# A change to a kernel

A Trainium2 kernel in raw Bass. Each change is traced through the code before it is run; then its result is given, and at the end why.

## The inputs

From the reference program:

~~~python
kernel_name = 'mk_metaformer_d1_conv_nhwc1024_r4_d81d26'
~~~

The reference program's inputs, by name, type and shape:

~~~text
x: float32 [1, 64, 32, 256]
L0_conv_pairs: float32 [1, 32, 32, 32]
L0_conv_ln_m_g: float32 [64]
L0_conv_ln_m_b: float32 [64]
L0_conv_ln_p_g: float32 [32]
L0_conv_ln_p_b: float32 [32]
L0_conv_Wq: float32 [64, 64]
L0_conv_Wk: float32 [64, 64]
L0_conv_Wv: float32 [64, 64]
L0_conv_Wg: float32 [64, 64]
L0_conv_bg: float32 [64]
L0_conv_Wb: float32 [32, 8]
L0_conv_Wo: float32 [64, 64]
L0_conv_bo: float32 [64]
L0_ffn_router_w: float32 [256, 8]
L0_ffn_router_b: float32 [8]
L0_ffn_gate_w: float32 [8, 256, 512]
L0_ffn_gate_b: float32 [8, 512]
L0_ffn_up_w: float32 [8, 256, 512]
L0_ffn_up_b: float32 [8, 512]
L0_ffn_down_w: float32 [8, 512, 256]
L0_ffn_down_b: float32 [8, 256]
~~~

## The kernel

This version passes the check below. Parts that the changes do not touch are left out, as marked.

~~~python
import concourse.bass as bass
from concourse import mybir
from contextlib import ExitStack
D_MODEL = 64
N_SEQ = 32
L_COL = 256
HEADS = 8
D_HEAD = D_MODEL // HEADS
P_DIM = 32
EXPERTS = 8
FF = 512
P = 128
N_HALF = N_SEQ // 2
QUADS = N_HALF // 4
L_HALF = L_COL // 2
GROUP = 4
CHUNK = 16
PAIR = 2 * CHUNK
PAIRS = L_COL // PAIR
TOK = CHUNK * N_SEQ
VCOL = D_HEAD + 1
Q_SCALE = float(D_HEAD) ** -0.5
TOKENS = D_MODEL * N_SEQ
TILES = TOKENS // P
TOP_K = 2
SLOTS = P
BLOCKS = (TOKENS * TOP_K + EXPERTS * (SLOTS - 1)) // SLOTS
BODY = (BLOCKS - 3) // 4
W_EXP = 2 * 2 * FF + (FF // P) * L_COL
# ... lines 30 to 32 left out
PIECE = ASSIGN // PIECES
EPS_COL = 1e-6
EPS_TOK = 1e-5
def build(nc, x, pairs, ln_m_g, ln_m_b, ln_p_g, ln_p_b, Wq, Wk, Wv, Wg, bg, Wb, Wo, bo,
          router_w, router_b, gate_w, gate_b, up_w, up_b, down_w, down_b, out):
    fp32, fp16, i32 = mybir.dt.float32, mybir.dt.float16, mybir.dt.int32
    ALU, ACT, AX = mybir.AluOpType, mybir.ActivationFunctionType, mybir.AxisListType
    ctx = ExitStack()
    with ctx:
# ... lines 42 to 45 left out
        x_rows = sb("x_rows", [P, N_HALF, L_COL])
        z_stack = sb("z_stack", [P, L_COL, N_SEQ], fp16)
        w_exp = sb("w_exp", [P, EXPERTS * 2 * W_EXP], fp16)
        w_stage = sb("w_stage", [P, 3, W_PIECE])
        kq = sb("kq", [P, GROUP * TOK + 2 * TOK])
# ... lines 51 to 53 left out
        v_t = sb("v_t", [P, 2, 8 * HEADS * GROUP * VCOL])
        gate = sb("gate", [P, 2, 2 * 4 * D_MODEL])
        g_pre = sb("g_pre", [P, 2 * 4 * D_MODEL])
        att_n = sb("att_n", [P, 4, 2, D_MODEL])
        att_t = sb("att_t", [P, TOK])
# ... lines 59 to 61 left out
        ident = sb("ident", [P, P])
# ... lines 63 to 66 left out
        bias_t = sb("bias_t", [64, 2 * P], fp16)
        pick = sb("pick", [64, P], fp16)
        head_mask = sb("head_mask", [P, GROUP])
        kb_head = sb("kb_head", [P, GROUP])
# ... lines 71 to 73 left out
        small_i = sb("small_i", [P, 2], i32)
        maxes = sb("maxes", [P, 2, 2 * CHUNK])
        rden = sb("rden", [P, 2, 32])
        wo_half2 = sb("wo_half2", [P, 2, D_MODEL])
        center = gate[:, 1, 0:P]
# ... lines 79 to 87 stand in the diff
        q_sb = [kq[:, GROUP * TOK + TOK * i:GROUP * TOK + TOK * (i + 1)] for i in range(2)]
# ... lines 89 to 110 stand in the diff
        pair_sd, pair_r, pair_t = (pair_c[:, 32 + 8 * i:40 + 8 * i] for i in range(3))
        eps_col, eps_tok = pair_c[:, 12:13], pair_c[:, 13:14]
        bn_pair = g_pre[:, 320:368].rearrange("p (j s) -> p j s", s=6)
        bn = g_pre[:, 0:96].rearrange("p (n s) -> p n s", s=6)
        bn2 = g_pre[:, 128:320].rearrange("p (n s) -> p n s", s=12)
        mv = small[:, 0:32].rearrange("p (n s) -> p n s", s=2)
        neg_mean = g_pre[:, 96:112]
# ... lines 118 to 124 stand in the diff
        rw_sb = small[:, 192:208].rearrange("p (c e) -> p c e", c=2)
        rb_row = small[:, 208:216]
# ... lines 127 to 134 stand in the diff
        down_b_all = et_flat
        x_t = [[half[:, TOK * k:TOK * k + TOK] for k in range(4)] for half in (qe_words, se_flat)]
# ... lines 137 to 194 left out
            def step(ins):
                ins.then_inc(signal, 1)
                count[0] += 1
                eng.wait_ge(signal, count[0])
                return count[0]
            return step
# ... lines 201 to 208 stand in the diff
            rden_ready norm_ready gate_ready gate_one gated_ready x1_ready w_hi_done w_hi_pool w_lo_done
# ... lines 210 to 214 left out
        s = {n: sem(n) for n in names}
# ... lines 216 to 234 stand in the diff
                parts = (gate_w[e].rearrange("(c p) i -> p c i", p=P), up_w[e].rearrange("(c p) i -> p c i", p=P),
                         down_w[e].rearrange("(c p) l -> p c l", p=P))
                for k in range(3):
                    if e >= 1:
                        if k < 2:
                            sp.wait_ge(s["w_hi_done"], 2 * (e - 1) + k + 1)
                        sp.wait_ge(s["w_lo_done"], 3 * (e - 1) + k + 1)
                    c = 2 if k < 2 else 4
# ... lines 243 to 263 stand in the diff
                cols = slice(L_HALF * part, L_HALF * (part + 1))
# ... lines 265 to 267 left out
            sp.wait_ge(s["zero_ready"], 1)
            sp.dma_start(out[TOKENS:TOKENS + SLOTS, :], ws_flat[:, 0:L_COL]).then_inc(s["pad_out"], 16)
# ... lines 270 to 293 left out
            for i in range(2):
                sp.wait_ge(s[f"y_landed{i}"], 16 * ((BLOCKS + 1 - i) // 2))
        @block.gpsimd
        def _(pool):
            const = steps(pool, s["const_p"])
            def eye(t):
# ... lines 300 to 305 stand in the diff
                rows = pick[32 * h:32 * h + 32, :].rearrange("p (u n) -> p u n", u=4)
                const(pool.memset(rows, 0.0))
# ... lines 308 to 327 stand in the diff
                pool.wait_ge(s["par_in"], 16 * N_PAR)
                prep(pool.tensor_scalar(w_fold, w_raw, g_col, None, ALU.mult))
            def split_weights():
                prep(pool.tensor_tensor(w_lo[0:64, :], w_fold[0:64, :], w_hi[0:64, :], ALU.subtract))
# ... lines 332 to 344 stand in the diff
            def weights_low(e, pieces):
                for k in pieces:
# ... lines 347 to 349 left out
                    pool.tensor_tensor(lo, w_stage[:, k, :], hi, ALU.subtract).then_inc(s["w_lo_done"], 1)
# ... lines 351 to 359 left out
            def pool_step(j):
# ... lines 361 to 365 left out
                weights_low(j, [1])
# ... lines 367 to 372 stand in the diff
                ins.then_inc(s["route_p"], 1)
# ... lines 374 to 440 left out
        def _(pe):
# ... lines 442 to 445 left out
            def fold_vectors():
                pe.wait_ge(s["par_in"], 16 * N_PAR)
                for h in range(2):
                    for k in range(4):
                        pe.matmul(bank[7][64 * h:64 * h + 64, k:k + 1], w_raw[0:64, 64 * k:64 * k + 64],
                                  b_col[0:64, :], start=True, stop=True)
                pe.wait_ge(s["r_in"], 32)
                for c in range(2):
                    mm = pe.matmul(bank[7][:, 8:16], minus_mean, rw_sb[:, c, :], start=(c == 0), stop=(c == 1))
# ... lines 455 to 513 stand in the diff
            def values(j, z):
                pe.wait_ge(s["q_ready"], j + 1)
                for t in range(8):
                    for w, st in ((w_hi, True), (w_lo, False)):
                        mm = pe.matmul(bank[4][:, D_MODEL * t:D_MODEL * t + D_MODEL],
                                       z[:, P * t:P * t + P], w[:, 128:192], start=st, stop=not st)
                mm.then_inc(s["v_ps"], 1)
            def gates(j, z):
                pe.wait_ge(s["k_ready"], GROUP * (j + 1))
                for w, st in ((w_hi, True), (w_lo, False)):
                    for c in range(2):
                        mm = pe.matmul(bank[5][64 * c:64 * c + 64, :], w[:, 192:256],
                                       z[:, TOK * c:TOK * c + TOK]
                                       .rearrange("p (q u n) -> p u q n", q=4, u=4), start=st, stop=not st)
# ... lines 528 to 534 stand in the diff
                        pe.matmul(bank[2 * c + g], pick[:],
                                  bias_t[:, P * g:P * g + P].unsqueeze(1).broadcast_to([64, 4, P]),
# ... lines 537 to 547 left out
                mm.then_inc(s["s_ps"], 1)
            def attend(j, c, par, first=False):
# ... lines 550 to 556 stand in the diff
                    for q in range(4):
                        mm = pe.matmul(av[32 * q:32 * q + 32, :, h, :],
                                       e_t[:, c, h // 4, P * q + 32 * (h % 4):P * q + 32 * (h % 4) + 32],
                                       v_tile[par][:, 4 * c + q, h, :, :], start=True, stop=True)
                mm.then_inc(s["av_ps"], 1)
# ... lines 562 to 568 left out
            def project_out(j):
                pe.wait_ge(s["gated_ready"], j + 1)
                turned = att_t[:].rearrange("p (u q h n) -> p h q u n", u=4, q=4, h=2)
                for c in range(2):
                    for h in range(2):
                        mm = pe.matmul(bank[7][64 * h:64 * h + 64, 256 * c:256 * c + 256], wo_half2[:, c, :],
                                       turned[:, h], start=True, stop=True)
# ... lines 576 to 605 stand in the diff
                for t in range(4):
                    mm = pe.transpose(bank[k][:, P * t:P * t + P], x_rows[:, 4 * k + t, P * c:P * c + P], ident[:])
                mm.then_inc(s["rt_ps"], 1)
# ... lines 609 to 661 left out
            GU = [[bank[0], bank[1]], [bank[2], bank[3]]]
            XT, HT, YB = bank[4], bank[5], bank[6]
# ... lines 664 to 738 left out
            pe_block(2 * BODY, 1, more=1)
# ... lines 740 to 753 stand in the diff
            act.wait_ge(s["mean_ready"], N_HALF)
# ... lines 755 to 789 stand in the diff
                    act.wait_ge(s["ones_ready"], N_ONES)
# ... lines 791 to 803 left out
            def queries_out(j):
# ... lines 805 to 818 stand in the diff
                act.activation(s_exp[:, c, :, :], s_exp[:, c, :, :], ACT.Exp).then_inc(s["exp_ready"], 1)
            def weights_high(e, k):
                act.wait_ge(s[f"w_in{k}"], 16 * (e + 1))
                act.activation(w_exp[:, bass.ds(e * 2 * W_EXP + k * W_PIECE, W_PIECE)], w_stage[:, k, :],
                               ACT.Copy).then_inc(s["w_hi_done"], 1)
            def act_step(j):
                more = j + 1 < PAIRS
# ... lines 826 to 846 stand in the diff
                act.wait_ge(s["rt_ps"], 4 * c + k + 1)
                act.activation(x_t[c][k], bank[k][:], ACT.Copy).then_inc(s["rt_sb"], 1)
# ... lines 849 to 907 left out
        def _(dve):
            step = steps(dve, s["dve_step"])
            n_v = [0]
            def const(ins):
                ins.then_inc(s["const_v"], 1)
                n_v[0] += 1
            def rsqrt(k, y, v, eps, sd, t, ready):
                dve.wait_ge(s["root_out"], k + 1)
                step(dve.reciprocal(y, sd))
                step(dve.scalar_tensor_tensor(out=t, in0=v, scalar=eps, in1=y, op0=ALU.add, op1=ALU.mult))
                step(dve.scalar_tensor_tensor(out=t, in0=t, scalar=-0.5, in1=y, op0=ALU.mult, op1=ALU.mult))
                last = dve.scalar_tensor_tensor(out=y, in0=t, scalar=1.5, in1=y, op0=ALU.add, op1=ALU.mult)
                if ready:
                    last.then_inc(ready, 1)
                else:
                    step(last)
# ... lines 924 to 926 left out
            const(dve.memset(eps_col, EPS_COL))
            const(dve.memset(eps_tok, EPS_TOK))
# ... lines 929 to 962 stand in the diff
                                     op1=ALU.mult).then_inc(s["negm_ready"], 1)
# ... lines 964 to 1026 stand in the diff
                                  AX.X, ALU.max).then_inc(s["max_ready"], 1)
# ... lines 1028 to 1060 left out
            def add_rows(j):
                dve.wait_ge(s["wo_ps"], j + 1)
                dst = x_rows[:, :, PAIR * j:PAIR * (j + 1)]
                dve.scalar_tensor_tensor(out=dst, in0=bank[7].rearrange("p (l n) -> p n l", l=PAIR),
                                         scalar=bo_col, in1=dst, op0=ALU.add, op1=ALU.add).then_inc(s["x1_ready"], 1)
            def dve_step(j):
                if j >= 1:
# ... lines 1068 to 1085 stand in the diff
            normalise(PAIRS - 1, 0)
            normalise(PAIRS - 1, 1)
            dve.memset(rw_pad, 0.0).then_inc(s["rw_ready"], 1)
            dve.wait_ge(s["rw_ready"], 1)
            dve.tensor_copy(rw_pad[:, :, 0:EXPERTS], rw_sb).then_inc(s["rw_ready"], 1)
# ... lines 1091 to 1254 left out
def kernel(**inputs):
# ... lines 1256 to 1261 left out
    for name in _INS:
        a = _np.ascontiguousarray(inputs[name])
        arrays[f"in_{name}_dram"] = a
        args.append(nc.dram_tensor(f"in_{name}_dram", a.shape, _mybir.dt.from_np(a.dtype), kind="ExternalInput").ap())
    args.append(nc.dram_tensor("out_dram", (TOKENS + SLOTS, L_COL), _mybir.dt.float32, kind="ExternalOutput").ap())
# ... lines 1267 to 1269 left out
~~~

## The check

Each version is built for the chip and then run in the instruction-level simulator with its race detector on. The run must end, and the outputs must be finite and agree with the reference within bounds. A version can fail by a data race, a semaphore race, a deadlock, NaN or inf, wrong values, a read of memory that it has not written, or a refusal by the build. The simulator fills memory that was never written with NaN and refuses most reads of bytes that still belong to an earlier tile. The race detector takes semaphore waits and drains, with what follows from them, as order. Queue order serves between TensorE's matmuls and transposes, except in the row-tile case below; on another engine it does not order a compute instruction's write after an earlier compute instruction's read, whatever the distance. It also counts as data races, when nothing orders them, two engines on one PSUM bank and 32-partition quadrant, reads included; two matmuls from different row tiles of one tiling mode into one bank and quadrant; and two Pool instructions in which different Q7 cores both read or both write the same 16 partitions, the cores being counted from each operand's start partition. A wait on an engine's compute instruction covers its earlier compute instructions. Most reads of SBUF or PSUM bytes last written under another tensor's name are refused, padding included.

## Change 1, to the kernel above

~~~diff
--- before.py
+++ after.py
@@ -79,9 +79,8 @@
         before = k_lo[:, 384:512]
         banks = ctx.enter_context(nc.psum_tensor("bank", [P, 8, 512], fp32))
         bank = [banks[:, i, :] for i in range(8)]
-        order = (0, 2, 1, 3)
-        stages = [(h, q) for h in range(2) for q in order]
-        stacked = [bank[k] for k in range(QUADS)] + [bank[6 + k % 2] for k in range(QUADS)]
+        stage_bank = [bank[k] for k in (0, 1, 2, 3, 6, 7, 6, 7)]
+        turn_bank = [bank[k] for k in (0, 1, 7, 7, 7, 7, 7, 7)]
         et_flat = e_t[:].rearrange("p a b c -> p (a b c)")
         se_flat = s_exp[:].rearrange("p a b c -> p (a b c)")
         k_exp = kq[:, 0:GROUP * TOK].rearrange("p (h t) -> p h t", h=GROUP)
@@ -89,22 +88,18 @@
         z_pair = [z_two[:, i, :] for i in range(2)]
         qe_words = kq[:, 0:GROUP * TOK]
         ve_flat = v_flat[:, 0:3072]
-        spare = [w_exp[:, 2 * W_EXP * e:2 * W_EXP * (e + 1)].bitcast(fp32) for e in (EXPERTS - 3, EXPERTS - 2, EXPERTS - 1)]
-        z_words = spare[2][:, 0:2048]
-        par_flat = spare[2][:, 2048:]
-        x_col = [t[:, 1024 * i:1024 * (i + 1)].rearrange("p (n l) -> p n l", n=4)
-                 for t, i in ((et_flat, 0), (et_flat, 1), (z_words, 1))]
-        x_col = [[t[:, n, :] for n in range(4)] for t in x_col]
-        x_col.append([t[:, L_COL * n:L_COL * (n + 1)] for t in (gate[:, 0, :], att_t) for n in range(2)])
-        squares = [se_flat[:, TOK * k:TOK * (k + 1)] for k in range(QUADS)]
-        z_tok = [kq[:, TOK * k:TOK * (k + 1)] for k in range(QUADS)]\
-            + [et_flat[:, TOK * k:TOK * (k + 1)] for k in range(QUADS)]
-        z_parts = [spare[0][:, TOK * k:TOK * (k + 1)] for k in range(6)]\
-            + [z_words[:, TOK * k:TOK * (k + 1)] for k in range(2)]
+        spare = {e: w_exp[:, 2 * W_EXP * e:2 * W_EXP * (e + 1)].bitcast(fp32) for e in range(2, EXPERTS)}
+        par_flat = spare[7][:, 2048:]
+        x_col = [spare[e][:, 1024 * i:1024 * (i + 1)].rearrange("p (n l) -> p n l", n=4) for e in (2, 3) for i in range(2)]
+        squares = [se_flat[:, TOK * k:TOK * (k + 1)] for k in range(QUADS)]\
+            + [spare[e][:, TOK * i:TOK * (i + 1)] for e, i in ((2, 4), (2, 5), (3, 4), (3, 5))]
+        z_tok = [spare[4][:, TOK * k:TOK * (k + 1)] for k in range(6)] + [spare[6][:, TOK * k:TOK * (k + 1)] for k in range(2)]
+        z_parts = [spare[5][:, TOK * k:TOK * (k + 1)] for k in range(6)]\
+            + [spare[6][:, TOK * k:TOK * (k + 1)] for k in (2, 3)]
         z_parts = [z.bitcast(fp16).rearrange("p (t s d) -> p t s d", t=8, s=2) for z in z_parts]
         w_raw = par_flat[:, 0:256]
         w_fold = par_flat[:, 256:512]
-        pr = [spare[1][:, 256 * i:256 * (i + 1)].rearrange("p (i c) -> p i c", c=P_DIM) for i in range(2)]
+        pr = [spare[6][:, 2048 + 256 * i:2304 + 256 * i].rearrange("p (i c) -> p i c", c=P_DIM) for i in range(2)]
         pair_g, pair_b = pair_c[:, 0:1], pair_c[:, 1:2]
         wb_sb = pair_c[:, 2:10]
         pair_mv = pair_c[:, 16:32].rearrange("p (j s) -> p j s", s=2)
@@ -118,7 +113,7 @@
         g_col, b_col, bo_col, bg_col, qb_col, kb_col, vb_col, gb_col = (small[:, 144 + i:145 + i] for i in range(8))
         v_tile = [v_t[:, i, :].rearrange("p (t h b c) -> p t h b c", t=8, h=HEADS, b=GROUP) for i in range(2)]
         N_TABLES = 11
-        N_CONST, N_PAR, N_CENTER, N_ONES, N_PREP = 10, 18, 7, 2 + 2 * 4, 1 + 1 + 1 + 1 + 2
+        N_CONST, N_PAR, N_CENTER, N_ONES, N_PREP = 10, 9, 7, 2 + 2 * 4, 1 + 1 + 1 + 1 + 2
         var_col, sd_col, rs_col, tmp_col = (small[:, 32 + 16 * i:48 + 16 * i] for i in range(4))
         sd_tok = small[:, 96:112]
         sum_tok, sd_all, rs_tok, tmp_tok = ([tok_s[:, h, i, :] for h in range(2)] for i in range(4))
@@ -127,8 +122,9 @@
         spare_row = small[:, 216:217]
         minus_mean = gate[:, 1, P:2 * P]
         wo_half = g_pre[:, 128:192]
+        group_a, group_b, group_c = (0,), (1, 2, 3), (4, 5, 6, 7)
         z_flat = z_stack[:].rearrange("p l n -> p (l n)")
-        z_stack_v = z_stack[:].rearrange("p (a l) (h n) -> p a l h n", a=2, h=2)
+        z_stack_v = z_stack[:].rearrange("p (k l) (h q i) -> p k h l q i", k=2 * QUADS, h=2, q=QUADS)
         xn = z_stack[:].rearrange("p l n -> p (l n)").bitcast(fp32).rearrange("p (n l) -> p n l", n=N_HALF)
         gate_b_all = x_rows[:].rearrange("p n l -> p (n l)")
         up_b_all = xn.rearrange("p n l -> p (n l)")
@@ -201,8 +197,8 @@
         names = """
             const_p const_v z_in0 z_in1 dve_step x_in0 x_in1 x_in2 x_in3 par_in pairs_in pair_par_in r_in
             w_in0 w_in1 w_in2 w_prep ones_ready pair_v pool_pair root_out table_loaded
-            stats_ready mean_ready negm_ready xcol_dve xcol_act cen_ready sq_ready sum_ready pair_stats
-            ztok_ready zhi_ready zlo_pool zlo_dve ztr_ready zst_act zst_dve
+            stats_ready mean_ready negm_ready xcol_dve xcol_act cen_ready sq_ready sum_ready pair_stats bias_hi
+            raw_ready ztok_ready zhi_act zhi_pool zlo_pool zlo_dve ztr_ready zst_act zst_dve
             pe_prep pe_bias vec_copied bias_copied
             q_ps k_ps v_ps g_ps s_ps av_ps at_ps wo_ps
             q_ready k_ready max_ready sub_ready exp_ready et_ready v_ready
@@ -216,19 +212,20 @@
         token_rows = nc.dram_tensor("token_rows", (TOKENS, L_COL), fp32, kind="Internal").ap()
         block = ctx.enter_context(nc.Block())
         x_view = x[0].rearrange("d (h n) l -> h d n l", h=2)
+        def stacked_act(k):
+            return max(1, k)
+        def stacked_dve(k):
+            return k + 2 if k else 1
         @block.sync
         def _(sp):
             for q in range(QUADS):
-                for h in range(2):
-                    sp.dma_start(x_rows[64 * h:64 * h + 64, 4 * q:4 * q + 4, :],
-                                 x_view[h, :, 4 * q:4 * q + 4, :]).then_inc(s[f"x_in{q}"], 16)
-            for h in range(2):
-                rows = slice(64 * h, 64 * h + 64)
-                for k, w in enumerate((Wq, Wk, Wv, Wg)):
-                    sp.dma_start(w_raw[rows, 64 * k:64 * k + 64], w).then_inc(s["par_in"], 16)
-                for col, v in ((g_col, ln_m_g), (b_col, ln_m_b), (bo_col, bo), (bg_col, bg)):
-                    sp.dma_start(col[rows, :], v.rearrange("(d a) -> d a", a=1)).then_inc(s["par_in"], 16)
-                sp.dma_start(wo_half[rows, :], Wo).then_inc(s["par_in"], 16)
+                sp.dma_start(x_rows[:, 4 * q:4 * q + 4, :], x_view[:, :, 4 * q:4 * q + 4, :]).then_inc(s[f"x_in{q}"], 16)
+            for k, w in enumerate((Wq, Wk, Wv, Wg)):
+                sp.dma_start(w_raw[:, 64 * k:64 * k + 64], w.unsqueeze(0).broadcast_to([2, D_MODEL, D_MODEL]))\
+                    .then_inc(s["par_in"], 16)
+            for col, v in ((g_col, ln_m_g), (b_col, ln_m_b), (bo_col, bo), (bg_col, bg)):
+                sp.dma_start(col, v.rearrange("(o d a) -> o d a", o=1, a=1).broadcast_to([2, D_MODEL, 1])).then_inc(s["par_in"], 16)
+            sp.dma_start(wo_half, Wo.unsqueeze(0).broadcast_to([2, D_MODEL, D_MODEL])).then_inc(s["par_in"], 16)
             sp.dma_start(rw_sb, router_w.rearrange("(c p) e -> p c e", p=P)).then_inc(s["r_in"], 16)
             sp.dma_start(rb_row, router_b.partition_broadcast(P)).then_inc(s["r_in"], 16)
             def load_weights(e):
@@ -243,21 +240,25 @@
                     sp.dma_start(w_stage[:, k, :].rearrange("p (c i) -> p c i", c=c),
                                  parts[k]).then_inc(s[f"w_in{k}"], 16)
             def copy_tokens(j):
-                if j == 4:
-                    sp.wait_ge(s["zst_dve"], 1 + QUADS)
-                if j >= 4:
+                if j < 6:
+                    sp.wait_ge(s["zst_act"], stacked_act(j))
+                    sp.wait_ge(s["zst_dve"], stacked_dve(j))
+                else:
                     sp.wait_ge(s["g_ps"], j - 1)
+                    sp.wait_ge(s["zst_act"], stacked_act(PAIRS - 1))
+                    sp.wait_ge(s["zst_dve"], stacked_dve(PAIRS - 1))
                 sp.dma_start(z_pair[j % 2], z_flat[:, PAIR * N_SEQ * j:PAIR * N_SEQ * (j + 1)])\
                     .then_inc(s[f"z_in{j % 2}"], 16)
-            load_weights(0)
-            sp.wait_ge(s["zst_act"], QUADS - 1)
-            sp.wait_ge(s["zst_dve"], 1)
-            copy_tokens(2)
-            copy_tokens(3)
-            for j in range(PAIRS - 1):
-                if j >= 1 and j + 3 < PAIRS:
-                    copy_tokens(j + 3)
-                load_weights(j + 1)
+            for e in range(3):
+                load_weights(e)
+            copy_tokens(4)
+            copy_tokens(5)
+            load_weights(3)
+            copy_tokens(6)
+            load_weights(4)
+            copy_tokens(7)
+            for e in range(5, EXPERTS):
+                load_weights(e)
             o_view = out[0:TOKENS, :].rearrange("(d h n) l -> h d n l", h=2, n=N_HALF)
             for part in range(2):
                 sp.wait_ge(s["x1_ready"], 1 + PAIRS // 2 * (part + 1))
@@ -300,6 +301,7 @@
                 const(pool.memset(t, 0.0))
                 const(pool.affine_select(out=t, in_=t, compare_op=ALU.not_equal, fill=1.0, base=0,
                                          pattern=[[-1, t.shape[1]]], channel_multiplier=1))
+            const(pool.iota(small_i[:, 0:1], pattern=[[0, 1]], base=0, channel_multiplier=1))
             eye(ident[:])
             eye(ident_h[:])
             for h in range(2):
@@ -308,20 +310,17 @@
                 const(pool.affine_select(out=rows, in_=rows, compare_op=ALU.not_equal, fill=1.0, base=0,
                                          pattern=[[0, 4], [-1, N_SEQ]], channel_multiplier=1))
             const(pool.memset(wo_half2[:], 0.0))
-            const(pool.iota(small_i[:, 0:1], pattern=[[0, 1]], base=0, channel_multiplier=1))
             mean_b = pair_mv[:, :, 0:1].broadcast_to([P, 8, P_DIM])
             rstd_b = pair_r.unsqueeze(2).broadcast_to([P, 8, P_DIM])
             pair = steps(pool, s["pool_pair"])
-            pool.wait_ge(s["pair_stats"], 16)
-            pair(pool.tensor_tensor(pr[0], pr[0], mean_b, ALU.subtract))
             prep = steps(pool, s["w_prep"])
             prep(pool.memset(w_lo[64:128, :], 0.0))
             ones = steps(pool, s["ones_ready"])
-            for b in range(2):
-                ones(pool.memset(v_t[:, b, :], 0.0))
-            for t in v_tile:
-                for u in range(4):
-                    ones(pool.memset(t[32 * u:32 * u + 32, :, :, u, D_HEAD], 1.0))
+            ones(pool.memset(v_t[:, 0, :], 0.0))
+            pool.wait_ge(s["pair_stats"], 16)
+            pair(pool.tensor_tensor(pr[0], pr[0], mean_b, ALU.subtract))
+            for u in range(4):
+                ones(pool.memset(v_tile[0][32 * u:32 * u + 32, :, :, u, D_HEAD], 1.0))
             pool.wait_ge(s["pair_v"], 1)
             pair(pool.tensor_tensor(pr[0], pr[0], rstd_b, ALU.mult))
             def prepare_weights():
@@ -332,13 +331,22 @@
                 for b in range(2):
                     rows = slice(64 * b, 64 * b + 64)
                     prep(pool.tensor_scalar(wo_half2[rows, b, :], wo_half[rows, :], 0.5, None, ALU.mult))
+            pool.wait_ge(s["xcol_dve"], 10)
             prepare_weights()
             prep(pool.tensor_copy(w_hi[:], w_fold))
             split_weights()
-            for k in range(0, 2 * QUADS, 2):
-                pool.wait_ge(s["zhi_ready"], k + 1)
-                pool.tensor_tensor(z_parts[k][:, :, 1, :], z_tok[k].rearrange("p (t d) -> p t d", t=8),
-                                   z_parts[k][:, :, 0, :], ALU.subtract).then_inc(s["zlo_pool"], 1)
+            ones(pool.memset(v_t[:, 1, :], 0.0))
+            for u in range(4):
+                ones(pool.memset(v_tile[1][32 * u:32 * u + 32, :, :, u, D_HEAD], 1.0))
+            def token_parts(k):
+                pool.wait_ge(s["ztok_ready"], k + 1)
+                tokens = z_tok[k].rearrange("p (t d) -> p t d", t=8)
+                pool.tensor_copy(z_parts[k][:, :, 0, :], tokens).then_inc(s["zhi_pool"], 1)
+                pool.wait_ge(s["zhi_pool"], k)
+                pool.tensor_tensor(z_parts[k][:, :, 1, :], tokens, z_parts[k][:, :, 0, :], ALU.subtract)\
+                    .then_inc(s["zlo_pool"], 1)
+            for k in group_b:
+                token_parts(k)
             def gate_plus_one(j):
                 pool.wait_ge(s["gate_ready"], j + 1)
                 pool.tensor_scalar(gate[:, j % 2, :], gate[:, j % 2, :], 1.0, None, ALU.add).then_inc(s["gate_one"], 1)
@@ -367,6 +375,12 @@
                 weights_split(j)
             for j in range(PAIRS):
                 pool_step(j)
+                if j == 0:
+                    token_parts(4)
+                    token_parts(5)
+                if j == 1:
+                    token_parts(6)
+                    token_parts(7)
             pool.wait_ge(s["x1_ready"], 1 + PAIRS)
             n_r = [0]
             def table(ins):
@@ -455,59 +469,73 @@
                 mm.then_inc(s["pe_prep"], 1)
             def pair_bias():
                 pe.wait_ge(s["pair_v"], 2)
-                pe.wait_ge(s["pair_par_in"], 12 * 16)
-                for i in range(N_SEQ):
+                pe.wait_ge(s["pair_par_in"], 3 * 16)
+                for n in range(N_SEQ):
+                    i = 8 * (n % 4) + n // 4
                     rows = slice(32 * (i // 8), 32 * (i // 8) + 32)
                     out_v = bank[6][rows, 0:64].rearrange("p (h i) -> p h i", i=8)
                     mm = pe.matmul(out_v[:, :, i % 8], pr[1][rows, i % 8, :], wb_sb[rows, :], start=True, stop=True)
                 mm.then_inc(s["pe_bias"], 1)
-            def centre(k):
-                h, q = stages[k]
-                if k < QUADS:
-                    pe.wait_ge(s["xcol_act"] if q == 1 else s["xcol_dve"], {0: 4, 2: 8, 1: 4, 3: 10}[q])
-                    if q == 3:
-                        pe.wait_ge(s["xcol_act"], 6)
-                if k == QUADS + 2:
-                    pe.wait_ge(s["bias_copied"], 8)
-                if k == QUADS + 3:
+            def centre(k, quarters=range(QUADS)):
+                if k == 4:
+                    pe.wait_ge(s["bias_hi"], 4)
+                    pe.wait_ge(s["bias_copied"], 4)
+                if k == 5:
                     pe.wait_ge(s["vec_copied"], 1)
-                for i in range(4):
-                    mm = pe.matmul(bank[k][:, P * i:P * i + P], x_col[q][i][:, L_HALF * h:L_HALF * h + L_HALF],
-                                   center, start=True, stop=True)
-                mm.then_inc(s["cen_ready"], 1)
+                if k >= 6:
+                    pe.wait_ge(s["sq_ready"], k - 1)
+                    pe.wait_ge(s["raw_ready"], k - 5)
+                for q in quarters:
+                    if k < QUADS:
+                        pe.wait_ge(s["xcol_act"] if q == 1 else s["xcol_dve"], {0: 4, 1: 4, 2: 8, 3: 10}[q])
+                        if q == 3:
+                            pe.wait_ge(s["xcol_act"], 6)
+                    mm = pe.matmul(stage_bank[k][:, P * q:P * q + P], x_col[q][:, :, PAIR * k:PAIR * k + PAIR], center,
+                                   start=True, stop=True)
+                    if q == QUADS - 1:
+                        mm.then_inc(s["cen_ready"], 1)
+            def stacked(k):
+                pe.wait_ge(s["zst_act"], stacked_act(k))
+                pe.wait_ge(s["zst_dve"], stacked_dve(k))
             def stack_tokens(k):
-                pe.wait_ge(s["zlo_dve"] if k % 2 else s["zlo_pool"], k // 2 + 1)
-                if k >= QUADS:
-                    pe.wait_ge(s["ztok_ready"], 2 * QUADS)
-                if k >= QUADS + 2:
-                    pe.wait_ge(s["zst_dve"], k - QUADS)
-                dst = stacked[k].bitcast(fp16)
+                if k == 0:
+                    pe.wait_ge(s["zlo_dve"], 1)
+                else:
+                    pe.wait_ge(s["zlo_pool"], k)
+                if k == 2:
+                    pe.wait_ge(s["sq_ready"], 2 * QUADS)
+                    pe.wait_ge(s["raw_ready"], QUADS)
+                if k in (3, 5, 7):
+                    stacked(k - 1)
+                if k in (4, 6):
+                    pe.wait_ge(s["x1_ready"], k // 2)
+                dst = turn_bank[k].bitcast(fp16)
                 for t in range(8):
                     mm = pe.transpose(dst[:, P * t:P * t + P], z_parts[k][:, t, :, :].rearrange("p s d -> p (s d)"),
                                       ident_h[:])
                 mm.then_inc(s["ztr_ready"], 1)
             pe.wait_ge(s["const_p"], N_CONST)
             pe.wait_ge(s["const_v"], N_CENTER)
+            fold_vectors()
             pair_bias()
-            fold_vectors()
-            for k in range(2 * QUADS):
-                centre(k)
             for k in range(QUADS):
-                stack_tokens(k)
+                centre(k, (0,))
+            for k in range(QUADS):
+                centre(k, (1, 2, 3))
+            stack_tokens(0)
             def tokens_of(j, par):
                 return z_flat[:, PAIR * N_SEQ * j:PAIR * N_SEQ * (j + 1)] if isinstance(j, int) else z_pair[par]
             def project(j, z, first=False):
                 if first:
                     pe.wait_ge(s["w_prep"], N_PREP)
-                    pe.wait_ge(s["zst_act"], QUADS - 1)
-                    pe.wait_ge(s["zst_dve"], 1)
+                    stacked(0)
                 else:
                     pe.wait_ge(s["v_ready"], GROUP * j)
                     pe.wait_ge(s["gate_ready"], j)
                 for k, ready in ((0, "q_ps"), (1, "k_ps")):
                     for w, st in ((w_hi, True), (w_lo, False)):
                         for c in range(2):
-                            mm = pe.matmul(bank[k if first else 4 + k][64 * c:64 * c + 64, :],
+                            mm = pe.matmul(bank[4 + k][64 * c:64 * c + 64, :],
                                            w[:, 64 * k:64 * k + 64],
                                            z[:, TOK * c:TOK * c + TOK], start=st, stop=not st)
                     mm.then_inc(s[ready], 1)
@@ -528,7 +556,11 @@
                 mm.then_inc(s["g_ps"], 1)
             def scores(j, par, first=False):
                 pe.wait_ge(s["k_ready"], GROUP * (j + 1))
-                if not first:
+                if first:
+                    stacked(1)
+                    pe.wait_ge(s["ztok_ready"], QUADS)
+                    pe.wait_ge(s["bias_copied"], 4)
+                else:
                     pe.wait_ge(s["sub_ready"], 2 * j)
                 for c in range(2):
                     for g in range(2):
@@ -550,7 +582,10 @@
                 pe.wait_ge(s["et_ready"], 2 * j + c + 1)
                 if c == 0:
                     pe.wait_ge(s["v_ready"], GROUP * (j + 1))
-                if not (first and c == 0):
+                if first and c == 0:
+                    pe.wait_ge(s["sq_ready"], 7)
+                    pe.wait_ge(s["raw_ready"], 3)
+                else:
                     pe.wait_ge(s["norm_ready"], 2 * j + c)
                 av = bank[6][:, 0:4 * HEADS * VCOL].rearrange("p (u h v) -> p u h v", u=4, h=HEADS)
                 for h in range(HEADS):
@@ -576,30 +611,44 @@
                 mm.then_inc(s["wo_ps"], 1)
             def pe_step(j, par, first=False):
                 z = tokens_of(j + 1, 1 - par)
-                if not isinstance(j, int):
-                    pe.wait_ge(s[f"z_in{1 - par}"], 8 * (j + 1) if par else 8 * j)
+                if isinstance(j, int):
+                    stacked(j + 1)
+                else:
+                    pe.wait_ge(s[f"z_in{1 - par}"], 8 * (j - 1) if par else 8 * (j - 2))
                 project(j + 1, z)
                 if not first:
+                    if isinstance(j, int):
+                        stacked(2 * j + 1)
                     turn_result(j - 1)
                 values(j + 1, z)
                 if not first:
                     project_out(j - 1)
                 attend(j, 0, par, first=first)
+                if first:
+                    centre(7)
                 scores(j + 1, 1 - par)
                 gates(j + 1, z)
+                if isinstance(j, int):
+                    stack_tokens(2 * j + 2)
                 attend(j, 1, par)
+                if isinstance(j, int):
+                    stack_tokens(2 * j + 3)
             z = tokens_of(0, 0)
             project(0, z, first=True)
-            pe.wait_ge(s["ztok_ready"], 2 * QUADS)
+            stack_tokens(1)
             values(0, z)
-            for k in range(QUADS, 2 * QUADS):
-                stack_tokens(k)
+            centre(4)
             scores(0, 0, first=True)
+            centre(5)
             gates(0, z)
+            centre(6)
             pe_step(0, 0, first=True)
-            with pe.Fori(0, PAIRS // 2 - 1) as i:
-                pe_step(2 * i + 1, 1)
-                pe_step(2 * i + 2, 0)
+            pe_step(1, 1)
+            pe_step(2, 0)
+            stacked(7)
+            with pe.Fori(0, PAIRS // 2 - 2) as i:
+                pe_step(2 * i + 3, 1)
+                pe_step(2 * i + 4, 0)
             def router_tokens(c, k):
                 if c == 1:
                     pe.wait_ge(s["rt_sb"], k + 1)
@@ -740,14 +789,12 @@
             pe_block(2 * BODY + 1, 0, more=0)
         @block.scalar
         def _(act):
-            for i in range(4):
-                rows = slice(32 * i, 32 * i + 32)
-                act.dma_start(pr[0][rows, :, :], pairs[0, :, 8 * i:8 * i + 8, :]).then_inc(s["pairs_in"], 16)
-            for i in range(4):
-                rows = slice(32 * i, 32 * i + 32)
-                act.dma_start(pair_g[rows, :], ln_p_g.rearrange("(c a) -> c a", a=1)).then_inc(s["pair_par_in"], 16)
-                act.dma_start(pair_b[rows, :], ln_p_b.rearrange("(c a) -> c a", a=1)).then_inc(s["pair_par_in"], 16)
-                act.dma_start(wb_sb[rows, :], Wb).then_inc(s["pair_par_in"], 16)
+            act.dma_start(pr[0], pairs[0].rearrange("i (q j) c -> q i j c", q=4)).then_inc(s["pairs_in"], 16)
+            act.dma_start(pair_g, ln_p_g.rearrange("(o c a) -> o c a", o=1, a=1).broadcast_to([4, P_DIM, 1]))\
+                .then_inc(s["pair_par_in"], 16)
+            act.dma_start(pair_b, ln_p_b.rearrange("(o c a) -> o c a", o=1, a=1).broadcast_to([4, P_DIM, 1]))\
+                .then_inc(s["pair_par_in"], 16)
+            act.dma_start(wb_sb, Wb.unsqueeze(0).broadcast_to([4, P_DIM, HEADS])).then_inc(s["pair_par_in"], 16)
             act.wait_ge(s["pair_stats"], 16)
             act.wait_ge(s["const_v"], N_CENTER)
             act.activation(pair_sd, pair_mv[:, :, 1], ACT.Sqrt, bias=eps_tok).then_inc(s["root_out"], 1)
@@ -755,35 +802,36 @@
             act.activation(sd_col, mv[:, :, 1], ACT.Sqrt, bias=eps_col).then_inc(s["root_out"], 1)
             act.wait_ge(s["negm_ready"], 1)
             for n in (4, 5, 6, 7, 14, 15):
-                act.activation(x_col[n // 4][n % 4], x_rows[:, n, :], ACT.Identity, bias=neg_mean[:, n:n + 1],
+                act.activation(x_col[n // 4][:, n % 4, :], x_rows[:, n, :], ACT.Identity, bias=neg_mean[:, n:n + 1],
                                scale=rs_col[:, n:n + 1]).then_inc(s["xcol_act"], 1)
+            bias_v = [bias_t[32 * i:32 * i + 32, :].rearrange("p (h i) -> p h i", i=N_SEQ) for i in range(2)]
+            act.wait_ge(s["pe_bias"], 1)
+            for i in range(4):
+                act.activation(bias_v[0][:, :, 8 * i:8 * i + 8],
+                               bank[6][32 * i:32 * i + 32, 0:64].rearrange("p (h i) -> p h i", i=8),
+                               ACT.Copy).then_inc(s["bias_hi"], 1)
             def squared(k):
                 act.wait_ge(s["cen_ready"], k + 1)
-                if k >= QUADS:
-                    act.wait_ge(s["sum_ready"], k - QUADS + 1)
-                act.activation(squares[k % QUADS], bank[k], ACT.Square, scale=1.0 / 8).then_inc(s["sq_ready"], 1)
-            def token_roots(h):
-                act.wait_ge(s["sum_ready"], QUADS * (h + 1))
-                act.activation(sd_all[h], sum_tok[h], ACT.Sqrt, bias=eps_tok).then_inc(s["root_out"], 1)
-            def high_parts(k):
-                act.wait_ge(s["ztok_ready"], k + 1)
-                act.activation(z_parts[k][:, :, 0, :], z_tok[k].rearrange("p (t d) -> p t d", t=8),
-                               ACT.Copy).then_inc(s["zhi_ready"], 1)
+                act.activation(squares[k], stage_bank[k], ACT.Square, scale=1.0 / 8).then_inc(s["sq_ready"], 1)
+            def token_roots(group):
+                act.wait_ge(s["sum_ready"], group[-1] + 1)
+                cols = slice(8 * group[0], 8 * group[-1] + 8)
+                act.activation(sd_all[0][:, cols], sum_tok[0][:, cols], ACT.Sqrt, bias=eps_tok).then_inc(s["root_out"], 1)
             def stack_out(k):
-                h, q = stages[k]
                 act.wait_ge(s["ztr_ready"], k + 1)
-                act.activation(z_stack_v[:, h, :, :, 4 * q:4 * q + 4],
-                               stacked[k].bitcast(fp16).rearrange("p (i h l) -> p l h i", i=4, h=2),
+                act.activation(z_stack_v[:, k, 0, :, :, :],
+                               turn_bank[k].bitcast(fp16).rearrange("p (q h i l) -> p h l q i", q=4, h=2, i=4)[:, 0],
                                ACT.Copy).then_inc(s["zst_act"], 1)
-            for k in range(QUADS):
-                squared(k)
-            token_roots(0)
-            for k in range(QUADS, 2 * QUADS):
-                squared(k)
-            for k in range(QUADS):
-                high_parts(k)
-            for k in range(QUADS - 1):
-                stack_out(k)
+            squared(0)
+            token_roots(group_a)
+            squared(1)
+            act.wait_ge(s["ztok_ready"], 1)
+            act.activation(z_parts[0][:, :, 0, :], z_tok[0].rearrange("p (t d) -> p t d", t=8),
+                           ACT.Copy).then_inc(s["zhi_act"], 1)
+            squared(2)
+            squared(3)
+            stack_out(0)
+            token_roots(group_b)
             def values_out(j):
                 act.wait_ge(s["v_ps"], j + 1)
                 if j == 0:
@@ -805,14 +853,14 @@
                 act.wait_ge(s["q_ps"], j + 1)
                 if j >= 2:
                     act.wait_ge(s["s_ps"], j - 1)
-                act.activation(q_sb[j % 2], bank[4 if j else 0], ACT.Identity, bias=qb_col, scale=Q_SCALE)\
+                act.activation(q_sb[j % 2], bank[4], ACT.Identity, bias=qb_col, scale=Q_SCALE)\
                     .then_inc(s["q_ready"], 1)
             def keys_out(j):
                 act.wait_ge(s["k_ps"], j + 1)
                 if j >= 1:
                     act.wait_ge(s["s_ps"], j)
                 for h in range(GROUP):
-                    act.activation(k_exp[:, h, :], bank[5 if j else 1], ACT.Identity, bias=kb_head[:, h:h + 1],
+                    act.activation(k_exp[:, h, :], bank[5], ACT.Identity, bias=kb_head[:, h:h + 1],
                                    scale=head_mask[:, h:h + 1]).then_inc(s["k_ready"], 1)
             def exps(j, c):
                 act.wait_ge(s["sub_ready"], 2 * j + c + 1)
@@ -826,21 +874,27 @@
                 if more:
                     queries_out(j + 1)
                 exps(j, 0)
+                if j == 0:
+                    squared(7)
                 if more:
                     keys_out(j + 1)
                 exps(j, 1)
                 weights_high(j, 0)
+                if j < 3:
+                    stack_out(2 * j + 2)
                 if more:
                     values_out(j + 1)
                     gate_tanh(j + 1)
+                if j < 3:
+                    stack_out(2 * j + 3)
                 weights_high(j, 1)
-            token_roots(1)
             queries_out(0)
             keys_out(0)
-            for k in range(QUADS, 2 * QUADS):
-                high_parts(k)
+            squared(4)
             values_out(0)
+            squared(5)
             gate_tanh(0)
+            squared(6)
             for j in range(PAIRS):
                 act_step(j)
             def tokens_out(c, k):
@@ -929,34 +983,38 @@
             dve.wait_ge(s["const_v"], 4)
             for h in range(2):
                 const(dve.memset(center[64 * h:64 * h + 64, 64 * h:64 * h + 64], -1.0 / D_MODEL))
-            dve.wait_ge(s["const_v"], 6)
-            dve.wait_ge(s["const_p"], N_CONST)
-            const(dve.tensor_tensor(center, center, ident[:], ALU.add))
-            assert n_v[0] == N_CENTER
+            dve.wait_ge(s["const_p"], 1)
             step(dve.tensor_scalar(small_i[:, 1:2], small_i[:, 0:1], 3, 3, ALU.logical_shift_right, ALU.bitwise_and))
             step(dve.tensor_copy(small[:, 150:151], small_i[:, 1:2]))
             for h in range(GROUP):
                 step(dve.tensor_scalar(head_mask[:, h:h + 1], small[:, 150:151], float(h), None, ALU.is_equal))
-            dve.wait_ge(s["pairs_in"], 64)
-            for i in range(8):
-                dve.bn_stats(bn_pair[:, i, :], pr[0][:, i, :]).then_inc(s["pair_stats"], 1)
-            dve.wait_ge(s["pair_stats"], 8)
-            for i in range(8):
-                dve.bn_aggr(pair_mv[:, i, :], bn_pair[:, i, :]).then_inc(s["pair_stats"], 1)
+            dve.wait_ge(s["const_v"], 6)
+            dve.wait_ge(s["const_p"], 1 + 2)
+            const(dve.tensor_tensor(center, center, ident[:], ALU.add))
+            assert n_v[0] == N_CENTER
             def statistics(rows, done):
                 for n in rows:
                     dve.bn_stats(bn[:, n, :], x_rows[:, n, :]).then_inc(s["stats_ready"], 1)
                 dve.wait_ge(s["stats_ready"], done + len(rows))
                 for n in rows:
                     dve.bn_aggr(mv[:, n, :], bn[:, n, :]).then_inc(s["mean_ready"], 1)
+            def pair_statistics():
+                dve.wait_ge(s["pairs_in"], 16)
+                for i in range(8):
+                    dve.bn_stats(bn_pair[:, i, :], pr[0][:, i, :]).then_inc(s["pair_stats"], 1)
+                dve.wait_ge(s["pair_stats"], 8)
+                for i in range(8):
+                    dve.bn_aggr(pair_mv[:, i, :], bn_pair[:, i, :]).then_inc(s["pair_stats"], 1)
             for q in range(QUADS):
-                dve.wait_ge(s[f"x_in{q}"], 32)
+                dve.wait_ge(s[f"x_in{q}"], 16)
                 statistics(range(4 * q, 4 * q + 4), 4 * q)
+                if q == 0:
+                    pair_statistics()
                 if q == 1:
                     rsqrt(0, pair_r, pair_mv[:, :, 1], EPS_TOK, pair_sd, pair_t, s["pair_v"])
             dve.wait_ge(s["pool_pair"], 2)
             step(dve.transpose(pr[1].rearrange("p i c -> p (i c)"), pr[0].rearrange("p i c -> p (i c)")))
-            dve.wait_ge(s["pair_par_in"], 12 * 16)
+            dve.wait_ge(s["pair_par_in"], 3 * 16)
             dve.tensor_scalar(pr[1], pr[1], pair_g, pair_b, ALU.mult, ALU.add).then_inc(s["pair_v"], 1)
             rsqrt(1, rs_col, mv[:, :, 1], EPS_COL, sd_col, tmp_col, None)
             dve.scalar_tensor_tensor(out=neg_mean, in0=mv[:, :, 0], scalar=-1.0, in1=rs_col, op0=ALU.mult,
@@ -964,63 +1022,73 @@
             def columns(q, count=4):
                 for i in range(count):
                     n = 4 * q + i
-                    dve.tensor_scalar(x_col[q][i], x_rows[:, n, :], mv[:, n, 0:1], rs_col[:, n:n + 1],
+                    dve.tensor_scalar(x_col[q][:, i, :], x_rows[:, n, :], mv[:, n, 0:1], rs_col[:, n:n + 1],
                                       ALU.subtract, ALU.mult).then_inc(s["xcol_dve"], 1)
             columns(0)
             columns(2)
             columns(3, 2)
-            dve.wait_ge(s["pe_bias"], 1)
             bias_v = [bias_t[32 * i:32 * i + 32, :].rearrange("p (h i) -> p h i", i=N_SEQ) for i in range(2)]
-            for i in range(4):
-                rows, cols = slice(32 * i, 32 * i + 32), slice(8 * i, 8 * i + 8)
-                dve.tensor_copy(bias_v[0][:, :, cols], bank[6][rows, 0:64].rearrange("p (h i) -> p h i", i=8))\
-                    .then_inc(s["bias_copied"], 1)
-            dve.wait_ge(s["bias_copied"], 4)
+            dve.wait_ge(s["bias_hi"], 4)
             for i in range(4):
                 rows, cols = slice(32 * i, 32 * i + 32), slice(8 * i, 8 * i + 8)
                 dve.tensor_tensor(bias_v[1][:, :, cols], bank[6][rows, 0:64].rearrange("p (h i) -> p h i", i=8),
                                   bias_v[0][:, :, cols], ALU.subtract).then_inc(s["bias_copied"], 1)
+            def token_sum(k):
+                dve.wait_ge(s["sq_ready"], k + 1)
+                dve.tensor_reduce(sum_tok[k // 4][:, 8 * (k % 4):8 * (k % 4) + 8], squares[k].rearrange("p (t d) -> p t d", t=8),
+                                  AX.X, ALU.add).then_inc(s["sum_ready"], 1)
+            def token_rsqrt(k, group):
+                cols = slice(8 * group[0], 8 * group[-1] + 8)
+                dve.wait_ge(s["sum_ready"], group[-1] + 1)
+                rsqrt(k, rs_tok[0][:, cols], sum_tok[0][:, cols], EPS_TOK, sd_all[0][:, cols], tmp_tok[0][:, cols], None)
+            def token_norm(k):
+                r = (rs_tok[k // 4][:, 8 * (k % 4):8 * (k % 4) + 8]).unsqueeze(2).broadcast_to([P, 8, D_MODEL])
+                tokens = z_tok[k].rearrange("p (t d) -> p t d", t=8)
+                dve.tensor_tensor(tokens, bank[k].rearrange("p (t d) -> p t d", t=8) if k < QUADS else tokens, r,
+                                  ALU.mult).then_inc(s["ztok_ready"], 1)
+            def stack_out(k, h):
+                dve.wait_ge(s["ztr_ready"], k + 1)
+                dve.tensor_copy(z_stack_v[:, k, h, :, :, :],
+                                turn_bank[k].bitcast(fp16).rearrange("p (q h i l) -> p h l q i", q=4, h=2, i=4)[:, h])\
+                    .then_inc(s["zst_dve"], 1)
+            def keep_raw(k):
+                dve.wait_ge(s["cen_ready"], k + 1)
+                dve.tensor_copy(z_tok[k], stage_bank[k]).then_inc(s["raw_ready"], 1)
+            def late_rsqrt():
+                v, y, t = sum_tok[1], rs_tok[1], tmp_tok[1]
+                dve.wait_ge(s["sum_ready"], 2 * QUADS)
+                step(dve.tensor_scalar(v, v, EPS_TOK, None, ALU.add))
+                step(dve.tensor_scalar(y.bitcast(i32), v.bitcast(i32), 1, None, ALU.logical_shift_right))
+                step(dve.tensor_scalar(y.bitcast(i32), y.bitcast(i32), -1.0, float(0x5f3759df), ALU.mult, ALU.add))
+                for _ in range(3):
+                    step(dve.tensor_tensor(t, v, y, ALU.mult))
+                    step(dve.scalar_tensor_tensor(out=t, in0=t, scalar=-0.5, in1=y, op0=ALU.mult, op1=ALU.mult))
+                    step(dve.scalar_tensor_tensor(out=y, in0=t, scalar=1.5, in1=y, op0=ALU.add, op1=ALU.mult))
+            token_sum(0)
             dve.wait_ge(s["pe_prep"], 1)
             step(dve.tensor_scalar(qb_col, bank[7][:, 0:1], Q_SCALE, None, ALU.mult))
             step(dve.tensor_copy(kb_col, bank[7][:, 1:2]))
+            token_rsqrt(2, group_a)
+            token_norm(0)
             step(dve.tensor_scalar(kb_head[:], head_mask[:], kb_col, None, ALU.mult))
             step(dve.tensor_copy(vb_col, bank[7][:, 2:3]))
+            dve.wait_ge(s["zhi_act"], 1)
+            dve.tensor_tensor(z_parts[0][:, :, 1, :], z_tok[0].rearrange("p (t d) -> p t d", t=8),
+                              z_parts[0][:, :, 0, :], ALU.subtract).then_inc(s["zlo_dve"], 1)
             step(dve.tensor_scalar(gb_col, bank[7][:, 3:4], bg_col, 0.5, ALU.add, ALU.mult))
             dve.tensor_tensor(rw_sb, rw_sb, bank[7][:, 8:16].unsqueeze(1).broadcast_to([P, 2, EXPERTS]),
                               ALU.add).then_inc(s["vec_copied"], 1)
-            def token_sums(h):
-                for k in range(QUADS * h, QUADS * (h + 1)):
-                    dve.wait_ge(s["sq_ready"], k + 1)
-                    dve.tensor_reduce(sum_tok[h][:, 8 * (k % QUADS):8 * (k % QUADS) + 8],
-                                      squares[k % QUADS].rearrange("p (t d) -> p t d", t=8),
-                                      AX.X, ALU.add).then_inc(s["sum_ready"], 1)
-            def token_norms(h):
-                dve.wait_ge(s["sum_ready"], QUADS * (h + 1))
-                rsqrt(2 + h, rs_tok[h], sum_tok[h], EPS_TOK, sd_all[h], tmp_tok[h], None)
-                for k in range(QUADS * h, QUADS * (h + 1)):
-                    r = rs_tok[h][:, 8 * (k % QUADS):8 * (k % QUADS) + 8].unsqueeze(2).broadcast_to([P, 8, D_MODEL])
-                    dve.tensor_tensor(z_tok[k].rearrange("p (t d) -> p t d", t=8),
-                                      bank[k].rearrange("p (t d) -> p t d", t=8), r,
-                                      ALU.mult).then_inc(s["ztok_ready"], 1)
-            def low_part(k):
-                dve.wait_ge(s["zhi_ready"], k + 1)
-                dve.tensor_tensor(z_parts[k][:, :, 1, :], z_tok[k].rearrange("p (t d) -> p t d", t=8),
-                                  z_parts[k][:, :, 0, :], ALU.subtract).then_inc(s["zlo_dve"], 1)
-            def stack_out(k):
-                h, q = stages[k]
-                dve.wait_ge(s["ztr_ready"], k + 1)
-                dve.tensor_copy(z_stack_v[:, h, :, :, 4 * q:4 * q + 4],
-                                stacked[k].bitcast(fp16).rearrange("p (i h l) -> p l h i", i=4, h=2))\
-                    .then_inc(s["zst_dve"], 1)
-            token_sums(0)
-            token_norms(0)
-            low_part(1)
-            low_part(3)
-            token_sums(1)
-            stack_out(3)
-            token_norms(1)
-            low_part(5)
-            low_part(7)
+            token_sum(1)
+            stack_out(0, 1)
+            token_sum(2)
+            token_sum(3)
+            token_rsqrt(3, group_b)
+            for k in group_b:
+                token_norm(k)
+            stack_out(1, 0)
+            stack_out(1, 1)
+            keep_raw(4)
+            token_sum(4)
             def row_maxes(j, c):
                 dve.wait_ge(s["s_ps"], j + 1)
                 dve.tensor_reduce(maxes[:, c, :], banks[:, 2 * c:2 * c + 2, :].rearrange("p g (a m) -> p (g a) m", m=N_SEQ),
@@ -1068,18 +1136,32 @@
                     normalise(j - 1, 0)
                 row_maxes(j, 0)
                 soften(j, 0)
+                if 1 <= j < 4:
+                    stack_out(2 * j + 1, 1)
                 if j >= 1:
                     normalise(j - 1, 1)
                 row_maxes(j, 1)
                 if j >= 1:
                     apply_gate(j - 1)
+                if j == 0:
+                    keep_raw(5)
+                    keep_raw(6)
                 turn(j, 0)
                 soften(j, 1)
+                if j == 0:
+                    token_sum(5)
+                    token_sum(6)
                 if j >= 1:
                     add_rows(j - 1)
                 turn(j, 1)
-            for k in range(QUADS, 2 * QUADS):
-                stack_out(k)
+                if j == 0:
+                    keep_raw(7)
+                    token_sum(7)
+                    late_rsqrt()
+                    for k in group_c:
+                        token_norm(k)
+                if j < 3:
+                    stack_out(2 * j + 2, 1)
             dve.sem_inc(s["x1_ready"], 1)
             for j in range(PAIRS):
                 dve_step(j)
~~~

### Trace

1. The diff in order.
 - Bank tables: `stage_bank` (0,1,2,3,6,7,6,7) and `turn_bank` (0,1,7,7,7,7,7,7) replace `stacked`.
 - Scratch: `x_col`, `squares` 4 to 7, `z_tok`, `z_parts`, `pr` and `par_flat` now lie in `spare[2..7]` of `w_exp`.
 - `N_PAR` becomes 9, and `z_stack_v` is cut by pair k.
 - Semaphores: `bias_hi`, `raw_ready`, `zhi_act`, `zhi_pool` are added, with helpers `stacked_act` and `stacked_dve`.
 - SP: fewer, wider DMAs; `copy_tokens` and weight loads reordered.
 - Pool: `iota` first, ones split, `token_parts` on Pool.
 - PE: `centre` by quarters, `stack_tokens` spread over steps, first projection in banks 4 and 5.
 - ACT: merged DMAs, high half of the bias, `squared` and `stack_out` spread out.
 - DVE: `token_sum`, `token_norm`, `keep_raw`, `late_rsqrt`, and `stack_out(k, h)`.

2. Scratch layout. `W_EXP` = 2048 + 1024 = 3072, so each `spare[e]` has 3072 fp32 words. `spare[2]` holds two x_col blocks (0:2048) and squares 4 and 5 (2048:3072); `spare[3]` is alike. `spare[6]` holds z_tok 6,7 in 0:1024, z_parts in 1024:2048 and `pr` in 2048:2560. `spare[7][2048:]` holds `w_raw` and `w_fold`. Nothing overlaps.

3. Do expert weights overwrite live scratch? ACT writes expert j in step j. x_col in `spare[2]` is last read by `centre(7)` in PE step 0, and ACT's `squared(7)` waits `cen_ready` 8 before ACT step 2. z_parts 0 to 5 in `spare[5]` are last read by `stack_tokens(5)` in PE step 1, and expert 5 comes much later. This closes.

4. DMA counts. `x_in{q}` has one DMA, 16, and DVE waits 16. `par_in` has 4 + 4 + 1 = 9 = `N_PAR`. `pair_par_in` has 3, waited as 3*16. `pairs_in` is 16. For z_in at j = 3, par = 1, PE waits z_in0 for 8*(3-1) = 16, given by `copy_tokens(4)`. Source and destination shapes differ in rank, [2,64,4,256] against [128,4,256], with equal element counts and the same order; the printed lines show no refusal.

5. Pool constants. iota 1, two eyes 4, pick 4, memset 1: 10 = `N_CONST`. DVE waits 1 before reading `small_i`, and 3 before reading `ident`, the eye's second instruction. Ones: 1+4+1+4 = 10 = `N_ONES`. `zhi_pool` at k = 1 waits 1 and at k = 4 waits 4, each the instruction just issued. Closed.

6. zst counts. ACT increments for k = 0, 2, 3, ..., 7, so pair k is in at max(1,k). DVE order is (0,1), (1,0), (1,1), (2,1), ..., giving 1, then 3 for k = 1, 4 for k = 2, 9 for k = 7. Both helpers match.

7. Can the new waits form a cycle? PE order is project(0), stack 1, values(0), centre 4, scores(0), centre 5, gates(0), centre 6. `centre(6)` waits sq 5 and raw 1, from `squared(4)` and `keep_raw(4)`, both needing only `cen_ready` 5. `attend(0,0)` waits sq 7 and raw 3; ACT issues `squared(6)` before its step 0, DVE issues `keep_raw(6)` before `turn(0,0)`. `stack_tokens(3)` needs zst_dve 4, given at the end of DVE step 0, whose `keep_raw(7)` needs only `centre(7)`, issued earlier by PE. PE step 1 needs `stacked(3)`, zst_dve 5, from DVE step 1 after `soften(1,0)`, fed by scores(1) in PE step 0. SP's `copy_tokens(4)` waits 4 and 6, reached in step 1 or its end. No cycle appears in the printed lines.

8. Numerics of `late_rsqrt`. The shift is bitwise on i32. The multiply-add runs in fp32, and the Trainium skill page on VectorE says integers are exact only below 2^24, so the seed loses low bits. Three Newton steps absorb that. The views fit: z_stack_v[:, k, h] is [p, 32, 4, 4] and the turned view is [p, 32, 4, 4]. No wrong value here.

9. Bias reads of bank 6. ACT copies four slices under `bias_hi`; DVE starts with `dve.wait_ge(s["bias_hi"], 4)`. Both engines read bank 6, but one after the other. Here an ordering wait exists.

10. Is there one for the split `stack_out`? PE's `stack_tokens(0)` writes bank 0 and increments `ztr_ready` to 1. ACT runs `act.wait_ge(s["ztr_ready"], k + 1)` and reads `turn_bank[0]` with `[:, 0]`; DVE runs `dve.wait_ge(s["ztr_ready"], k + 1)` and reads `turn_bank[0]` with `[:, h]`, h = 1. h is a free-dimension index, so both read bank 0 on all 128 partitions, hence in all four quadrants. ACT comes here after `squared(3)`. DVE comes after `token_sum(1)`, which needed only sq_ready 2. DVE's later `token_sum(2)` waits only for `squared(2)`, still ahead of ACT's `stack_out(0)` in ACT's queue. ACT's next wait is sum_ready 4 in `token_roots(group_b)`, after its own read. Thus neither read waits for the other. Disjoint columns do not help: the Trainium skill's PSUM page says any two engines on one bank and quadrant collide, reads against reads included.

11. Same question for `keep_raw(4)` and `squared(4)`. Both wait `cen_ready` 5 and both read `stage_bank[4]` = bank 6. DVE's `keep_raw(4)` stands before `token_sum(4)`, so its wait on sq_ready 5 comes after the raw read. ACT waits on nothing from `raw_ready`. Unordered, and likewise k = 5, 6, 7. The split of `stack_out(2)` in bank 7 is the same: ACT and DVE both start from ztr_ready 3.

12. By contrast `token_norm(k)` for k below 4 reads bank k after the sum that follows `squared(k)`, so that sharing is ordered.

13. Weighing. Counts, scratch lifetimes and progress close. The cross-engine reads of bank 0, then bank 6 and bank 7, have no order on any schedule. Bank 0 is met first, before any output, and the stated check counts such reads as races. The forecast is a PSUM bank conflict between ScalarE and VectorE at `stack_out(0)`, or at the `squared`/`keep_raw` pairs that follow.

Verdict before the run: it fails with a data race (chance of passing: 7 in 100).

### Result

The version was refused by the build.

~~~text
AssertionError: matmul: the stationary operand (lhsT) lowers to [[24576, 128], [256, 4], [1, 32]], which must be a [K, M] pattern with exactly one free dimension (got 3 dims including the partition dim); slice or rearrange lhsT so its free dims merge (the compiler back end: "RHS AP can only have one free dimension")
  line 1349, in kernel: build(nc, *args)
  line 454, in build: @block.tensor
  line 522, in _: centre(k, (0,))
  line 493, in centre: mm = pe.matmul(stage_bank[k][:, P * q:P * q + P], x_col[q][:, :, PAIR * k:PAIR * k + PAIR], center,
~~~

## Trying a fix

The message refuses the `lhsT` of `pe.matmul` at line 493 in `centre`, reached from `centre(k, (0,))` at line 522. Change 1 lays `x_col[q]` out as 4 rows of 256 words, so `[:, :, PAIR * k:PAIR * k + PAIR]` takes `[1, 32]` in each of `[256, 4]`. Step 256 is not 32, so the two free dimensions cannot merge. A repair needs the 128 words of a pair side by side, row-major in (n, l), the order that `turn_bank` is read in. Storing each block as (k, n, l) keeps one matmul per quarter. Every printed reader and writer of `x_col` is mended. Behind the refusal stand the unordered bank reads of steps 10 and 11; they need DVE behind ACT, so two waits go in too.

~~~diff
--- before.py
+++ after.py
@@ -91,5 +91,6 @@
         spare = {e: w_exp[:, 2 * W_EXP * e:2 * W_EXP * (e + 1)].bitcast(fp32) for e in range(2, EXPERTS)}
         par_flat = spare[7][:, 2048:]
-        x_col = [spare[e][:, 1024 * i:1024 * (i + 1)].rearrange("p (n l) -> p n l", n=4) for e in (2, 3) for i in range(2)]
+        x_col = [spare[e][:, 1024 * i:1024 * (i + 1)] for e in (2, 3) for i in range(2)]
+        x_col_rows = [t.rearrange("p (k n l) -> p n k l", n=4, l=PAIR) for t in x_col]
         squares = [se_flat[:, TOK * k:TOK * (k + 1)] for k in range(QUADS)]\
             + [spare[e][:, TOK * i:TOK * (i + 1)] for e, i in ((2, 4), (2, 5), (3, 4), (3, 5))]
@@ -491,5 +492,5 @@
                         if q == 3:
                             pe.wait_ge(s["xcol_act"], 6)
-                    mm = pe.matmul(stage_bank[k][:, P * q:P * q + P], x_col[q][:, :, PAIR * k:PAIR * k + PAIR], center,
+                    mm = pe.matmul(stage_bank[k][:, P * q:P * q + P], x_col[q][:, P * k:P * k + P], center,
                                    start=True, stop=True)
                     if q == QUADS - 1:
@@ -803,5 +804,6 @@
             act.wait_ge(s["negm_ready"], 1)
             for n in (4, 5, 6, 7, 14, 15):
-                act.activation(x_col[n // 4][:, n % 4, :], x_rows[:, n, :], ACT.Identity, bias=neg_mean[:, n:n + 1],
+                act.activation(x_col_rows[n // 4][:, n % 4, :, :], x_rows[:, n, :].rearrange("p (k l) -> p k l", l=PAIR),
+                               ACT.Identity, bias=neg_mean[:, n:n + 1],
                                scale=rs_col[:, n:n + 1]).then_inc(s["xcol_act"], 1)
             bias_v = [bias_t[32 * i:32 * i + 32, :].rearrange("p (h i) -> p h i", i=N_SEQ) for i in range(2)]
@@ -1023,5 +1025,6 @@
                 for i in range(count):
                     n = 4 * q + i
-                    dve.tensor_scalar(x_col[q][:, i, :], x_rows[:, n, :], mv[:, n, 0:1], rs_col[:, n:n + 1],
+                    dve.tensor_scalar(x_col_rows[q][:, i, :, :], x_rows[:, n, :].rearrange("p (k l) -> p k l", l=PAIR),
+                                      mv[:, n, 0:1], rs_col[:, n:n + 1],
                                       ALU.subtract, ALU.mult).then_inc(s["xcol_dve"], 1)
             columns(0)
@@ -1049,9 +1052,10 @@
             def stack_out(k, h):
                 dve.wait_ge(s["ztr_ready"], k + 1)
+                dve.wait_ge(s["zst_act"], stacked_act(k))
                 dve.tensor_copy(z_stack_v[:, k, h, :, :, :],
                                 turn_bank[k].bitcast(fp16).rearrange("p (q h i l) -> p h l q i", q=4, h=2, i=4)[:, h])\
                     .then_inc(s["zst_dve"], 1)
             def keep_raw(k):
-                dve.wait_ge(s["cen_ready"], k + 1)
+                dve.wait_ge(s["sq_ready"], k + 1)
                 dve.tensor_copy(z_tok[k], stage_bank[k]).then_inc(s["raw_ready"], 1)
             def late_rsqrt():
~~~

The stationary slice becomes one run of 128 words, and the 8 blocks fill the same 1024, so no space is added. DVE now reads each shared bank after ACT: `squared(k)` precedes `keep_raw(k)`, and ACT's `stack_out(k)` precedes DVE's half. ACT's waits before those reads need only earlier DVE work in the printed lines, so no cycle appears. The risks are a left-out wait in ACT's steps and further refusals or races hidden in so large a change. Chance of passing: 50 in 100.

The patched version passed the check.

The build accepts the new operand and the check passes; the patched version was not run on a chip. The (k, n, l) layout cures the refusal and keeps one matmul per quarter. The words need not lie side by side, as the text before the run says: the rule asks for one free dimension, not for a step of 1. No run tested the two waits alone, so neither is proven needed; by the code both order real bank sharing, except at `stack_out(1, ...)`, which DVE does alone, and probably `keep_raw(7)`, which seems ordered already. The bank rule does not itself need DVE behind ACT: either order keeps the two reads apart. They give up the overlap of ACT's and DVE's reads of one bank. Alternatively, one engine could do both reads of a bank.

## Why change 1 failed

The deciding rule comes from the message: `lhsT` must be a [K, M] pattern with exactly one free dimension. The old kernel was protected by `x_col[q][i][:, L_HALF * h:L_HALF * h + L_HALF]`, one contiguous run of 128 words for each matmul. The build refuses the failing version, so no program exists and nothing reaches a chip.

The trace in hindsight. No step checked the free dimensions of the stationary operand. Step 2 checked `x_col` only for overlap, and steps 4 and 8 checked shapes of DMAs and of `z_stack_v`. That the new slice suits a matmul was assumed.

Steps 10 and 11 name a second fault, never shown by a run because the build stopped first and the patch added waits for it. By the printed lines the `stack_out(0)` reads of bank 0 have no order in the failing version. In the patched version DVE's `stack_out` also waits `zst_act`, and `keep_raw` waits `sq_ready` instead of `cen_ready`.

Step 11 overreaches with k = 7. `keep_raw(7)` follows `turn(0, 1)`, and ACT issues `squared(7)` before `exps(0, 1)`, so that pair is likely ordered, though the wait in `turn` is left out. Step 13 then ranked a run-time race first, without settling that the build would accept each new operand.

To carry over. When a change replaces a contiguous matmul stationary operand with a slice across several rows, write out its step and count per dimension and check that the free dimensions merge into one. Do this before weighing any race, since a build refusal comes first.
